# A change to a kernel

A Trainium2 kernel in Tile for eight cores. Each change is traced through the code before it is run; then its result is given, and at the end why.

## The inputs

From the reference program:

~~~python
kernel_name = 'mk_xattn_ffn_d1_seqx_r4_f18d63'
~~~

The reference program's inputs, by name, type and shape, before any split over the cores:

~~~text
x: bfloat16 [32, 112, 256]
ctx_1024: bfloat16 [32, 375, 256]
L0_xattn_ln_l_w: bfloat16 [256]
L0_xattn_ln_l_b: bfloat16 [256]
L0_xattn_ln_c_w: bfloat16 [256]
L0_xattn_ln_c_b: bfloat16 [256]
L0_xattn_Wq: bfloat16 [256, 1024]
L0_xattn_Wkv: bfloat16 [256, 2048]
L0_xattn_Wo: bfloat16 [1024, 256]
L0_xattn_bo: bfloat16 [256]
L0_ffn_w1_w: bfloat16 [1024, 256]
L0_ffn_w1_s: bfloat16 [1024]
L0_ffn_w2_w: bfloat16 [1024, 256]
L0_ffn_w2_s: bfloat16 [1024]
L0_ffn_h1_w: bfloat16 [1024, 1024]
L0_ffn_h1_s: bfloat16 [1024]
L0_ffn_h2_w: bfloat16 [1024, 1024]
L0_ffn_h2_s: bfloat16 [1024]
L0_ffn_w3_w: bfloat16 [256, 1024]
L0_ffn_w3_s: bfloat16 [256]
~~~

## The kernel

This version passes the check below.

~~~python
import concourse.bass as bass
import concourse.tile as tile
from concourse import mybir
from concourse.masks import make_identity
from concourse.kernels.custom_comms.mesh import tile_mesh_allgather_device
BF = mybir.dt.bfloat16
F32 = mybir.dt.float32
ACT = mybir.ActivationFunctionType
ALU = mybir.AluOpType
AX = mybir.AxisListType
PSUM = bass.MemoryType.PSUM
NB = 4
N = 112
S = 375
SP_ = 125
D = 256
H = 16
DH = 64
INNER = 1024
HID = 1024
EPS = 1e-5
CLIP = 11.0
GROUPS = [list(range(8))]
def input_shard_spec():
    b = (("core_a", "core_b", "hbm"), None, None)
    return {"x": b, "ctx_1024": b}
def kernel(tc, ins, outs):
    nc = tc.nc
    x, ctx = ins["x"], ins["ctx_1024"]
    Wq, Wkv, Wo = ins["L0_xattn_Wq"], ins["L0_xattn_Wkv"], ins["L0_xattn_Wo"]
    out = outs[0]
    with (
        tc.tile_pool(name="const", bufs=1) as cp,
        tc.tile_pool(name="work", bufs=2) as wp,
        tc.tile_pool(name="small", bufs=4) as sp,
        tc.tile_pool(name="ps_proj", bufs=3, space=PSUM) as pproj,
        tc.tile_pool(name="ps_s", bufs=2, space=PSUM) as pss,
        tc.tile_pool(name="ps_o", bufs=1, space=PSUM) as pso,
    ):
        ctx_sb = []
        for b in range(NB):
            ctx_t = cp.tile([SP_, 3, D], BF, name=f"ctx{b}")
            ctx_sb.append(ctx_t)
        x_sb = cp.tile([N, NB, D], BF, name="x_sb")
        wq = cp.tile([128, 2, INNER], BF, name="wq")
        wkv = cp.tile([128, 2, 2 * INNER], BF, name="wkv")
        wo = cp.tile([128, 8, D], BF, name="wo")
        vec_sb = cp.tile([40, 128], BF, name="vec_sb")
        bo_bc = cp.tile([N, D], BF, name="bo_bc")
        s3_bc = cp.tile([N, D], BF, name="s3_bc")
        nc.sync.dma_start(out=ctx_sb[0][:], in_=ctx[0].rearrange("(p j) d -> p j d", j=3))
        nc.sync.dma_start(out=x_sb[:], in_=x[:, :, :].rearrange("b n d -> n b d"))
        wkv_v = Wkv[:, :].rearrange("(k p) o -> p k o", p=128)
        nc.scalar.dma_start(out=wkv[:, :, 0:INNER], in_=wkv_v[:, :, 0:INNER])
        nc.scalar.dma_start(out=wq[:], in_=Wq[:, :].rearrange("(k p) o -> p k o", p=128))
        nc.scalar.dma_start(out=wkv[:, :, INNER:], in_=wkv_v[:, :, INNER:])
        row = 0
        vec_rows = {}
        for nm in ["L0_xattn_ln_c_w", "L0_xattn_ln_c_b", "L0_xattn_ln_l_w", "L0_xattn_ln_l_b",
                   "L0_ffn_w1_s", "L0_ffn_w2_s", "L0_ffn_h1_s", "L0_ffn_h2_s"]:
            n = ins[nm].shape[0] // 128
            nc.gpsimd.dma_start(out=vec_sb[row:row + n, :], in_=ins[nm][:].rearrange("(r p) -> r p", p=128))
            vec_rows[nm] = row
            row += n
        for b in range(1, NB):
            nc.sync.dma_start(out=ctx_sb[b][:], in_=ctx[b].rearrange("(p j) d -> p j d", j=3))
        nc.sync.dma_start(out=wo[:], in_=Wo[:, :].rearrange("(j p) o -> p j o", p=128))
        nc.sync.dma_start(out=bo_bc[:], in_=ins["L0_xattn_bo"][:].unsqueeze(0).to_broadcast([N, D]))
        nc.sync.dma_start(out=s3_bc[:], in_=ins["L0_ffn_w3_s"][:].unsqueeze(0).to_broadcast([N, D]))
        ident = cp.tile([128, 128], BF, name="ident")
        make_identity(nc, ident[:])
        nhalf = cp.tile([128, 4], F32, name="nhalf")
        nc.gpsimd.memset(nhalf[:], -0.5)
        vaug = [cp.tile([128, 3, H, DH + 1], BF, name=f"vaug{i}") for i in range(2)]
        for t in vaug:
            nc.gpsimd.memset(t[:, :, :, DH:DH + 1], 1.0)
        NPB = 4
        pbuf = [cp.tile([N, 4, 384], BF, name=f"pbuf{i}") for i in range(NPB)]
        ptb = [cp.tile([128, 12 * N + 16], BF, name=f"ptb{i}") for i in range(NPB)]
        for t in pbuf:
            nc.gpsimd.memset(t[:, :, S:384], 0.0)
        for t in ptb:
            nc.gpsimd.memset(t[:, 12 * N:], 0.0)
        def psum1(dt=F32, n=512):
            return pproj.tile([128, n], dt, name="pj")
        vps = psum1(BF, 1024)
        nc.tensor.transpose(vps[:, 0:40], vec_sb[:], ident[0:40, 0:40])
        vec = cp.tile([128, 40], F32, name="vec")
        nc.vector.tensor_copy(vec[:], vps[:, 0:40])
        def col(nm, k):
            r = vec_rows[nm] + k
            return vec[:, r:r + 1]
        w1T = cp.tile([128, 2, HID], BF, name="w1T")
        w2T = cp.tile([128, 2, HID], BF, name="w2T")
        h1T = cp.tile([128, 8, HID], BF, name="h1T")
        h2T = cp.tile([128, 8, HID], BF, name="h2T")
        w3T = cp.tile([128, 8, D], BF, name="w3T")
        def wt_pieces():
            for t, nm in ((w1T, "L0_ffn_w1_w"), (w2T, "L0_ffn_w2_w")):
                yield t[:], ins[nm][:, :]
            for t, nm in ((h1T, "L0_ffn_h1_w"), (h2T, "L0_ffn_h2_w")):
                for r in range(0, HID, 256):
                    yield t[:, :, r:r + 256], ins[nm][r:r + 256, :]
            yield w3T[:], ins["L0_ffn_w3_w"][:, :]
        pieces = list(wt_pieces())
        def load_piece():
            if pieces:
                o, i = pieces.pop(0)
                nc.sync.dma_start_transpose(out=o, in_=i)
        def ln_stats(src, rows, nt, mul, add, name):
            st = sp.tile([128, 4, 6], F32, name="st")
            mv = sp.tile([128, 4, 2], F32, name="mv")
            for j in range(nt):
                nc.vector.bn_stats(st[:rows, j, :], src(j))
                nc.vector.bn_aggr(mv[:rows, j, :], st[:rows, j, :])
            ve = sp.tile([128, 4], F32, name="ve")
            nc.gpsimd.tensor_scalar(ve[:rows, :nt], mv[:rows, 0:nt, 1], mul, add, ALU.mult, ALU.add)
            rs = sp.tile([128, 4], F32, name="rs")
            nc.gpsimd.tensor_tensor(rs[:rows, :nt], ve[:rows, :nt], nhalf[:rows, :nt], ALU.pow)
            nm = sp.tile([128, 4], F32, name="nm")
            nc.vector.scalar_tensor_tensor(nm[:rows, :nt], mv[:rows, 0:nt, 0], -1.0, rs[:rows, :nt], ALU.mult, ALU.mult)
            return rs, nm
        def ctx_prep(b):
            src = ctx_sb[b]
            rs, nm = ln_stats(lambda j: src[:, j, :], SP_, 3, 1.0, EPS, "c")
            z = wp.tile([SP_, 3, D], BF, name="cz")
            eng = nc.vector if b == 0 else nc.gpsimd
            for j in range(3):
                eng.tensor_scalar(z[:, j, :], src[:, j, :], rs[:SP_, j:j + 1], nm[:SP_, j:j + 1], ALU.mult, ALU.add)
            cT = wp.tile([128, 2, S], BF, name="cT")
            for k in range(2):
                tp = psum1(BF, 1024)
                for j in range(3):
                    nc.tensor.transpose(tp[:, j * SP_ + j:j * SP_ + j + SP_], z[:, j, k * 128:(k + 1) * 128], ident[0:SP_, 0:SP_])
                nc.vector.tensor_scalar(
                    cT[:, k, :].rearrange("p (j s) -> p j s", j=3),
                    tp[:, 0:378].rearrange("p (j s) -> p j s", j=3)[:, :, 0:SP_],
                    col("L0_xattn_ln_c_w", k), col("L0_xattn_ln_c_b", k), ALU.mult, ALU.add)
            return cT
        qT = cp.tile([128, 8, NB, N], BF, name="qT")
        xb = cp.tile([N, NB, D], F32, name="xb")
        def q_prep():
            rs, nm = ln_stats(lambda j: x_sb[:, j, :], N, NB, 1.0 + EPS, EPS * EPS, "q")
            z = wp.tile([N, NB, D], BF, name="xz")
            for j in range(NB):
                nc.vector.tensor_scalar(z[:, j, :], x_sb[:, j, :], rs[:N, j:j + 1], nm[:N, j:j + 1], ALU.mult, ALU.add)
            lT = wp.tile([128, 2, NB * N], BF, name="lT")
            for k in range(2):
                tp = psum1(BF, 1024)
                for j in range(NB):
                    nc.tensor.transpose(tp[:, j * N:(j + 1) * N], z[:, j, k * 128:(k + 1) * 128], ident[0:N, 0:N])
                nc.vector.tensor_scalar(lT[:, k, :], tp[:, 0:NB * N], col("L0_xattn_ln_l_w", k), col("L0_xattn_ln_l_b", k), ALU.mult, ALU.add)
            for m in range(8):
                ps = psum1()
                for k in range(2):
                    nc.tensor.matmul(ps[:, 0:NB * N], lhsT=wq[:, k, m * 128:(m + 1) * 128], rhs=lT[:, k, :], start=(k == 0), stop=(k == 1))
                nc.scalar.activation(qT[:, m, :, :].rearrange("p b n -> p (b n)"), ps[:, 0:NB * N], ACT.Copy, scale=DH ** -0.5)
            for j in range(NB):
                nc.gpsimd.tensor_tensor(xb[:, j, :], x_sb[:, j, :], bo_bc[:], ALU.add)
        x1 = cp.tile([N, NB, D], F32, name="x1")
        zT = cp.tile([128, 2, NB, N], BF, name="zT")
        gcount = [0]
        def attention(b, cT):
            kT = wp.tile([128, 8, S], BF, name="kT")
            va = vaug[b % 2]
            for m in range(8):
                ps = psum1()
                for k in range(2):
                    nc.tensor.matmul(ps[:, 0:S], lhsT=wkv[:, k, m * 128:(m + 1) * 128], rhs=cT[:, k, :], start=(k == 0), stop=(k == 1))
                nc.scalar.copy(kT[:, m, :], ps[:, 0:S])
            if b == 0:
                q_prep()
            rows = [128, 128, S - 256]
            for c in range(3):
                r = rows[c]
                for hf in range(2):
                    ps = psum1()
                    for k in range(2):
                        nc.tensor.matmul(ps[:r, :], lhsT=cT[:, k, c * 128:c * 128 + r], rhs=wkv[:, k, INNER + hf * 512:INNER + (hf + 1) * 512], start=(k == 0), stop=(k == 1))
                    nc.scalar.copy(va[:r, c, hf * 8:(hf + 1) * 8, 0:DH], ps[:r, :].rearrange("p (h d) -> p h d", d=DH))
            o_sb = wp.tile([N, INNER], BF, name="o_sb")
            for g in range(4):
                gi = gcount[0] % NPB
                gcount[0] += 1
                P, PT = pbuf[gi], ptb[gi]
                for pr in range(2):
                    m = g * 2 + pr
                    sps = pss.tile([N, 2, 512], F32, name="sps")
                    for hh in range(2):
                        nc.tensor.matmul(sps[:, hh, 0:S], lhsT=qT[hh * 64:(hh + 1) * 64, m, b, :], rhs=kT[hh * 64:(hh + 1) * 64, m, :], start=True, stop=True)
                    nmx = sp.tile([N, 2], F32, name="nmx")
                    nc.vector.tensor_reduce(nmx[:], sps[:, :, 0:S], axis=AX.X, op=ALU.max, negate=True)
                    bias = sp.tile([N, 2], F32, name="bias")
                    nc.vector.tensor_scalar(bias[:], nmx[:], -CLIP, CLIP, ALU.max, ALU.min)
                    low = sp.tile([N, 2], F32, name="low")
                    nc.scalar.activation(low[:], bias[:], ACT.Exp, bias=-CLIP)
                    for hh in range(2):
                        ph = P[:, pr * 2 + hh, 0:S]
                        nc.scalar.activation(ph, sps[:, hh, 0:S], ACT.Exp, bias=bias[:, hh:hh + 1])
                    for hh in range(2):
                        ph = P[:, pr * 2 + hh, 0:S]
                        nc.vector.tensor_scalar(ph, ph, 1.0, low[:, hh:hh + 1], ALU.min, ALU.max)
                nc.sync.dma_start_transpose(out=PT[:, 0:12 * N].rearrange("p (c n) -> p c n", n=N), in_=P[:].rearrange("p h s -> p (h s)"))
                load_piece()
                ops = pso.tile([128, 4, DH + 1], F32, name="ops")
                for hh in range(4):
                    for c in range(3):
                        r = rows[c]
                        o0 = (hh * 3 + c) * N
                        nc.tensor.matmul(ops[:, hh, :], lhsT=PT[:r, o0:o0 + 128], rhs=va[:r, c, g * 4 + hh, :], start=(c == 0), stop=(c == 2))
                rc = sp.tile([N, 4], F32, name="rc")
                nc.vector.reciprocal(rc[:], ops[:N, :, DH])
                nc.vector.tensor_tensor(
                    o_sb[:, g * 256:(g + 1) * 256].rearrange("p (h d) -> p h d", d=DH),
                    ops[:N, :, 0:DH], rc[:].unsqueeze(2).to_broadcast([N, 4, DH]), ALU.mult)
            oT = wp.tile([128, 8, N], BF, name="oT")
            nc.sync.dma_start_transpose(out=oT[:], in_=o_sb[:])
            ps = psum1()
            for j in range(8):
                nc.tensor.matmul(ps[:N, 0:D], lhsT=oT[:, j, :], rhs=wo[:, j, :], start=(j == 0), stop=(j == 7))
            nc.vector.tensor_tensor(x1[:, b, :], ps[:N, 0:D], xb[:, b, :], ALU.add)
            rs, nm = ln_stats(lambda j: x1[:, b, :], N, 1, 1.0, EPS, "f")
            z = wp.tile([N, D], BF, name="fz")
            nc.vector.tensor_scalar(z[:], x1[:, b, :], rs[:N, 0:1], nm[:N, 0:1], ALU.mult, ALU.add)
            tp = psum1(BF, 1024)
            for k in range(2):
                nc.tensor.transpose(tp[:, k * N:(k + 1) * N], z[:, k * 128:(k + 1) * 128], ident[0:N, 0:N])
            nc.vector.tensor_copy(zT[:, :, b, :], tp[:, 0:2 * N].rearrange("p (k n) -> p k n", k=2))
        T = 2 * N
        def ffn(half):
            zt = zT[:, :, half * 2:half * 2 + 2, :].rearrange("p k b n -> p k (b n)")
            hT = wp.tile([128, 8, T], BF, name="hT")
            for m in range(8):
                ps = psum1()
                for w, off in ((w1T, 0), (w2T, T)):
                    for k in range(2):
                        nc.tensor.matmul(ps[:, off:off + T], lhsT=w[:, k, m * 128:(m + 1) * 128], rhs=zt[:, k, :], start=(k == 0), stop=(k == 1))
                a = sp.tile([128, T], F32, name="sil")
                nc.scalar.activation(a[:], ps[:, 0:T], ACT.Silu, scale=col("L0_ffn_w1_s", m))
                nc.vector.scalar_tensor_tensor(hT[:, m, :], ps[:, T:2 * T], col("L0_ffn_w2_s", m), a[:], ALU.mult, ALU.mult)
            for w, nm in ((h1T, "L0_ffn_h1_s"), (h2T, "L0_ffn_h2_s")):
                h2 = wp.tile([128, 8, T], BF, name="hT")
                for m in range(8):
                    ps = psum1()
                    for k in range(8):
                        nc.tensor.matmul(ps[:, 0:T], lhsT=w[:, k, m * 128:(m + 1) * 128], rhs=hT[:, k, :], start=(k == 0), stop=(k == 7))
                    nc.scalar.activation(h2[:, m, :], ps[:, 0:T], ACT.Gelu, scale=col(nm, m))
                hT = h2
            y = wp.tile([N, 2, D], BF, name="y")
            for j in range(2):
                ps = psum1()
                for k in range(8):
                    nc.tensor.matmul(ps[:N, 0:D], lhsT=hT[:, k, j * N:(j + 1) * N], rhs=w3T[:, k, :], start=(k == 0), stop=(k == 7))
                t = sp.tile([N, D], F32, name="yt")
                nc.vector.tensor_tensor(t[:], ps[:N, 0:D], s3_bc[:], ALU.mult)
                nc.vector.tensor_tensor(y[:, j, :], t[:], x1[:, half * 2 + j, :], ALU.add)
            return y
        def gather(half, y):
            ev = cp.tile([N, 8, 2 * D], BF, name=f"ev{half}")
            tile_mesh_allgather_device(tc, ev[:], y[:].rearrange("p b d -> p (b d)"), "R p f -> S p R f", replica_groups=GROUPS)
            o = out[:, :, :].rearrange("(r b) n d -> n r b d", b=NB)
            for j in range(2):
                nc.sync.dma_start(out=o[:, :, half * 2 + j, :], in_=ev[:, :, j * D:(j + 1) * D])
        for b in range(NB):
            cT = ctx_prep(b)
            attention(b, cT)
        while pieces:
            load_piece()
        y0 = ffn(0)
        y1 = ffn(1)
        gather(0, y0)
        gather(1, y1)
~~~

## The check

Each version is built for the chip and then run in the instruction-level simulator with its race detector on. The run must end, and the outputs must be finite and agree with the reference within bounds. A version can fail by a data race, a semaphore race, a deadlock, NaN or inf, wrong values, a read of memory that it has not written, or a refusal by the build. The simulator fills memory that was never written with NaN and refuses most reads of bytes that still belong to an earlier tile. Tile gives a tile its slot at its first write; tiles of one tag take their slots in the order in which the code first writes them, while other ready work may be reordered; a deadlock over slots is found when the kernel is built.

## Change 1, to the kernel above

~~~diff
--- before.py
+++ after.py
@@ -37,10 +37,7 @@
         tc.tile_pool(name="ps_s", bufs=2, space=PSUM) as pss,
         tc.tile_pool(name="ps_o", bufs=1, space=PSUM) as pso,
     ):
-        ctx_sb = []
-        for b in range(NB):
-            ctx_t = cp.tile([SP_, 3, D], BF, name=f"ctx{b}")
-            ctx_sb.append(ctx_t)
+        ctx_sb = [cp.tile([SP_, 3, D], BF, name=f"ctx{b}") for b in range(NB)]
         x_sb = cp.tile([N, NB, D], BF, name="x_sb")
         wq = cp.tile([128, 2, INNER], BF, name="wq")
         wkv = cp.tile([128, 2, 2 * INNER], BF, name="wkv")
@@ -48,12 +45,24 @@
         vec_sb = cp.tile([40, 128], BF, name="vec_sb")
         bo_bc = cp.tile([N, D], BF, name="bo_bc")
         s3_bc = cp.tile([N, D], BF, name="s3_bc")
-        nc.sync.dma_start(out=ctx_sb[0][:], in_=ctx[0].rearrange("(p j) d -> p j d", j=3))
+        wkv_v = Wkv[:, :].rearrange("(k p) o -> p k o", p=128)
+        def load_ctx(b):
+            nc.sync.dma_start(out=ctx_sb[b][:], in_=ctx[b].rearrange("(p j) d -> p j d", j=3))
+        load_ctx(0)
+        nc.scalar.dma_start(out=wkv[:, :, 0:INNER], in_=wkv_v[:, :, 0:INNER])
         nc.sync.dma_start(out=x_sb[:], in_=x[:, :, :].rearrange("b n d -> n b d"))
-        wkv_v = Wkv[:, :].rearrange("(k p) o -> p k o", p=128)
-        nc.scalar.dma_start(out=wkv[:, :, 0:INNER], in_=wkv_v[:, :, 0:INNER])
         nc.scalar.dma_start(out=wq[:], in_=Wq[:, :].rearrange("(k p) o -> p k o", p=128))
-        nc.scalar.dma_start(out=wkv[:, :, INNER:], in_=wkv_v[:, :, INNER:])
+        load_ctx(1)
+        nc.sync.dma_start(out=wkv[:, :, INNER:], in_=wkv_v[:, :, INNER:])
+        load_ctx(2)
+        load_ctx(3)
+        nc.sync.dma_start(out=wo[:], in_=Wo[:, :].rearrange("(j p) o -> p j o", p=128))
+        nc.sync.dma_start(out=bo_bc[:], in_=ins["L0_xattn_bo"][:].unsqueeze(0).to_broadcast([N, D]))
+        nc.sync.dma_start(out=s3_bc[:], in_=ins["L0_ffn_w3_s"][:].unsqueeze(0).to_broadcast([N, D]))
+        ident = cp.tile([128, 128], BF, name="ident")
+        make_identity(nc, ident[:])
+        nhalf = cp.tile([128, 4], F32, name="nhalf")
+        nc.gpsimd.memset(nhalf[:], -0.5)
         row = 0
         vec_rows = {}
         for nm in ["L0_xattn_ln_c_w", "L0_xattn_ln_c_b", "L0_xattn_ln_l_w", "L0_xattn_ln_l_b",
@@ -62,31 +71,24 @@
             nc.gpsimd.dma_start(out=vec_sb[row:row + n, :], in_=ins[nm][:].rearrange("(r p) -> r p", p=128))
             vec_rows[nm] = row
             row += n
-        for b in range(1, NB):
-            nc.sync.dma_start(out=ctx_sb[b][:], in_=ctx[b].rearrange("(p j) d -> p j d", j=3))
-        nc.sync.dma_start(out=wo[:], in_=Wo[:, :].rearrange("(j p) o -> p j o", p=128))
-        nc.sync.dma_start(out=bo_bc[:], in_=ins["L0_xattn_bo"][:].unsqueeze(0).to_broadcast([N, D]))
-        nc.sync.dma_start(out=s3_bc[:], in_=ins["L0_ffn_w3_s"][:].unsqueeze(0).to_broadcast([N, D]))
-        ident = cp.tile([128, 128], BF, name="ident")
-        make_identity(nc, ident[:])
-        nhalf = cp.tile([128, 4], F32, name="nhalf")
-        nc.gpsimd.memset(nhalf[:], -0.5)
         vaug = [cp.tile([128, 3, H, DH + 1], BF, name=f"vaug{i}") for i in range(2)]
-        for t in vaug:
-            nc.gpsimd.memset(t[:, :, :, DH:DH + 1], 1.0)
         NPB = 4
         pbuf = [cp.tile([N, 4, 384], BF, name=f"pbuf{i}") for i in range(NPB)]
         ptb = [cp.tile([128, 12 * N + 16], BF, name=f"ptb{i}") for i in range(NPB)]
-        for t in pbuf:
-            nc.gpsimd.memset(t[:, :, S:384], 0.0)
-        for t in ptb:
-            nc.gpsimd.memset(t[:, 12 * N:], 0.0)
+        def memsets():
+            for t in vaug:
+                nc.gpsimd.memset(t[:, :, :, DH:DH + 1], 1.0)
+            for t in pbuf:
+                nc.gpsimd.memset(t[:, :, S:384], 0.0)
+            for t in ptb:
+                nc.gpsimd.memset(t[:, 12 * N:], 0.0)
         def psum1(dt=F32, n=512):
             return pproj.tile([128, n], dt, name="pj")
-        vps = psum1(BF, 1024)
-        nc.tensor.transpose(vps[:, 0:40], vec_sb[:], ident[0:40, 0:40])
         vec = cp.tile([128, 40], F32, name="vec")
-        nc.vector.tensor_copy(vec[:], vps[:, 0:40])
+        def vec_prep():
+            vps = psum1(BF, 1024)
+            nc.tensor.transpose(vps[:, 0:40], vec_sb[:], ident[0:40, 0:40])
+            nc.vector.tensor_copy(vec[:], vps[:, 0:40])
         def col(nm, k):
             r = vec_rows[nm] + k
             return vec[:, r:r + 1]
@@ -95,19 +97,16 @@
         h1T = cp.tile([128, 8, HID], BF, name="h1T")
         h2T = cp.tile([128, 8, HID], BF, name="h2T")
         w3T = cp.tile([128, 8, D], BF, name="w3T")
-        def wt_pieces():
-            for t, nm in ((w1T, "L0_ffn_w1_w"), (w2T, "L0_ffn_w2_w")):
-                yield t[:], ins[nm][:, :]
-            for t, nm in ((h1T, "L0_ffn_h1_w"), (h2T, "L0_ffn_h2_w")):
-                for r in range(0, HID, 256):
-                    yield t[:, :, r:r + 256], ins[nm][r:r + 256, :]
-            yield w3T[:], ins["L0_ffn_w3_w"][:, :]
-        pieces = list(wt_pieces())
+        pieces = [(w1T[:], ins["L0_ffn_w1_w"][:, :]), (w2T[:], ins["L0_ffn_w2_w"][:, :])]
+        for t, nm in ((h1T, "L0_ffn_h1_w"), (h2T, "L0_ffn_h2_w")):
+            for r in range(0, HID, 256):
+                pieces.append((t[:, :, r:r + 256], ins[nm][r:r + 256, :]))
+        pieces.append((w3T[:], ins["L0_ffn_w3_w"][:, :]))
         def load_piece():
             if pieces:
                 o, i = pieces.pop(0)
                 nc.sync.dma_start_transpose(out=o, in_=i)
-        def ln_stats(src, rows, nt, mul, add, name):
+        def ln_stats(src, rows, nt, mul, add):
             st = sp.tile([128, 4, 6], F32, name="st")
             mv = sp.tile([128, 4, 2], F32, name="mv")
             for j in range(nt):
@@ -117,156 +116,269 @@
             nc.gpsimd.tensor_scalar(ve[:rows, :nt], mv[:rows, 0:nt, 1], mul, add, ALU.mult, ALU.add)
             rs = sp.tile([128, 4], F32, name="rs")
             nc.gpsimd.tensor_tensor(rs[:rows, :nt], ve[:rows, :nt], nhalf[:rows, :nt], ALU.pow)
+            return mv, rs
+        def ln_apply(eng, z, src, mv, rs, rows, nt):
+            if eng is nc.vector:
+                for j in range(nt):
+                    eng.tensor_scalar(z(j), src(j), mv[:rows, j, 0:1], rs[:rows, j:j + 1], ALU.subtract, ALU.mult)
+                return
             nm = sp.tile([128, 4], F32, name="nm")
-            nc.vector.scalar_tensor_tensor(nm[:rows, :nt], mv[:rows, 0:nt, 0], -1.0, rs[:rows, :nt], ALU.mult, ALU.mult)
-            return rs, nm
-        def ctx_prep(b):
+            eng.tensor_scalar(nm[:rows, :nt], mv[:rows, 0:nt, 0], -1.0, None, ALU.mult)
+            eng.tensor_tensor(nm[:rows, :nt], nm[:rows, :nt], rs[:rows, :nt], ALU.mult)
+            for j in range(nt):
+                eng.tensor_scalar(z(j), src(j), rs[:rows, j:j + 1], nm[:rows, j:j + 1], ALU.mult, ALU.add)
+        cz, cT = {}, {}
+        def ctx_ln(b):
             src = ctx_sb[b]
-            rs, nm = ln_stats(lambda j: src[:, j, :], SP_, 3, 1.0, EPS, "c")
-            z = wp.tile([SP_, 3, D], BF, name="cz")
-            eng = nc.vector if b == 0 else nc.gpsimd
-            for j in range(3):
-                eng.tensor_scalar(z[:, j, :], src[:, j, :], rs[:SP_, j:j + 1], nm[:SP_, j:j + 1], ALU.mult, ALU.add)
-            cT = wp.tile([128, 2, S], BF, name="cT")
+            mv, rs = ln_stats(lambda j: src[:, j, :], SP_, 3, 1.0, EPS)
+            cz[b] = wp.tile([SP_, 3, D], BF, name="cz")
+            ln_apply(nc.vector if b == 0 else nc.gpsimd, lambda j: cz[b][:, j, :], lambda j: src[:, j, :], mv, rs, SP_, 3)
+        def ctx_tr(b):
+            cT[b] = wp.tile([128, 2, S], BF, name="cT")
             for k in range(2):
                 tp = psum1(BF, 1024)
                 for j in range(3):
-                    nc.tensor.transpose(tp[:, j * SP_ + j:j * SP_ + j + SP_], z[:, j, k * 128:(k + 1) * 128], ident[0:SP_, 0:SP_])
+                    nc.tensor.transpose(tp[:, j * 126:j * 126 + SP_], cz[b][:, j, k * 128:(k + 1) * 128], ident[0:SP_, 0:SP_])
                 nc.vector.tensor_scalar(
-                    cT[:, k, :].rearrange("p (j s) -> p j s", j=3),
+                    cT[b][:, k, :].rearrange("p (j s) -> p j s", j=3),
                     tp[:, 0:378].rearrange("p (j s) -> p j s", j=3)[:, :, 0:SP_],
                     col("L0_xattn_ln_c_w", k), col("L0_xattn_ln_c_b", k), ALU.mult, ALU.add)
-            return cT
         qT = cp.tile([128, 8, NB, N], BF, name="qT")
         xb = cp.tile([N, NB, D], F32, name="xb")
-        def q_prep():
-            rs, nm = ln_stats(lambda j: x_sb[:, j, :], N, NB, 1.0 + EPS, EPS * EPS, "q")
-            z = wp.tile([N, NB, D], BF, name="xz")
-            for j in range(NB):
-                nc.vector.tensor_scalar(z[:, j, :], x_sb[:, j, :], rs[:N, j:j + 1], nm[:N, j:j + 1], ALU.mult, ALU.add)
-            lT = wp.tile([128, 2, NB * N], BF, name="lT")
+        xz = cp.tile([N, NB, D], BF, name="xz")
+        lT = cp.tile([128, 2, NB * N], BF, name="lT")
+        def q_ln():
+            mv, rs = ln_stats(lambda j: x_sb[:, j, :], N, NB, 1.0 + EPS, EPS * EPS)
+            ln_apply(nc.vector, lambda j: xz[:, j, :], lambda j: x_sb[:, j, :], mv, rs, N, NB)
+        def q_tr():
             for k in range(2):
                 tp = psum1(BF, 1024)
                 for j in range(NB):
-                    nc.tensor.transpose(tp[:, j * N:(j + 1) * N], z[:, j, k * 128:(k + 1) * 128], ident[0:N, 0:N])
+                    nc.tensor.transpose(tp[:, j * N:(j + 1) * N], xz[:, j, k * 128:(k + 1) * 128], ident[0:N, 0:N])
                 nc.vector.tensor_scalar(lT[:, k, :], tp[:, 0:NB * N], col("L0_xattn_ln_l_w", k), col("L0_xattn_ln_l_b", k), ALU.mult, ALU.add)
-            for m in range(8):
-                ps = psum1()
-                for k in range(2):
-                    nc.tensor.matmul(ps[:, 0:NB * N], lhsT=wq[:, k, m * 128:(m + 1) * 128], rhs=lT[:, k, :], start=(k == 0), stop=(k == 1))
-                nc.scalar.activation(qT[:, m, :, :].rearrange("p b n -> p (b n)"), ps[:, 0:NB * N], ACT.Copy, scale=DH ** -0.5)
+        def q_unit(m):
+            ps = psum1()
+            for k in range(2):
+                nc.tensor.matmul(ps[:, 0:NB * N], lhsT=wq[:, k, m * 128:(m + 1) * 128], rhs=lT[:, k, :], start=(k == 0), stop=(k == 1))
+            nc.vector.tensor_scalar(qT[:, m, :, :].rearrange("p b n -> p (b n)"), ps[:, 0:NB * N], DH ** -0.5, None, ALU.mult)
+        def xb_prep():
             for j in range(NB):
                 nc.gpsimd.tensor_tensor(xb[:, j, :], x_sb[:, j, :], bo_bc[:], ALU.add)
         x1 = cp.tile([N, NB, D], F32, name="x1")
         zT = cp.tile([128, 2, NB, N], BF, name="zT")
-        gcount = [0]
-        def attention(b, cT):
-            kT = wp.tile([128, 8, S], BF, name="kT")
-            va = vaug[b % 2]
-            for m in range(8):
-                ps = psum1()
-                for k in range(2):
-                    nc.tensor.matmul(ps[:, 0:S], lhsT=wkv[:, k, m * 128:(m + 1) * 128], rhs=cT[:, k, :], start=(k == 0), stop=(k == 1))
-                nc.scalar.copy(kT[:, m, :], ps[:, 0:S])
-            if b == 0:
-                q_prep()
-            rows = [128, 128, S - 256]
-            for c in range(3):
-                r = rows[c]
-                for hf in range(2):
-                    ps = psum1()
-                    for k in range(2):
-                        nc.tensor.matmul(ps[:r, :], lhsT=cT[:, k, c * 128:c * 128 + r], rhs=wkv[:, k, INNER + hf * 512:INNER + (hf + 1) * 512], start=(k == 0), stop=(k == 1))
-                    nc.scalar.copy(va[:r, c, hf * 8:(hf + 1) * 8, 0:DH], ps[:r, :].rearrange("p (h d) -> p h d", d=DH))
-            o_sb = wp.tile([N, INNER], BF, name="o_sb")
-            for g in range(4):
-                gi = gcount[0] % NPB
-                gcount[0] += 1
-                P, PT = pbuf[gi], ptb[gi]
-                for pr in range(2):
-                    m = g * 2 + pr
-                    sps = pss.tile([N, 2, 512], F32, name="sps")
-                    for hh in range(2):
-                        nc.tensor.matmul(sps[:, hh, 0:S], lhsT=qT[hh * 64:(hh + 1) * 64, m, b, :], rhs=kT[hh * 64:(hh + 1) * 64, m, :], start=True, stop=True)
-                    nmx = sp.tile([N, 2], F32, name="nmx")
-                    nc.vector.tensor_reduce(nmx[:], sps[:, :, 0:S], axis=AX.X, op=ALU.max, negate=True)
-                    bias = sp.tile([N, 2], F32, name="bias")
-                    nc.vector.tensor_scalar(bias[:], nmx[:], -CLIP, CLIP, ALU.max, ALU.min)
-                    low = sp.tile([N, 2], F32, name="low")
-                    nc.scalar.activation(low[:], bias[:], ACT.Exp, bias=-CLIP)
-                    for hh in range(2):
-                        ph = P[:, pr * 2 + hh, 0:S]
-                        nc.scalar.activation(ph, sps[:, hh, 0:S], ACT.Exp, bias=bias[:, hh:hh + 1])
-                    for hh in range(2):
-                        ph = P[:, pr * 2 + hh, 0:S]
-                        nc.vector.tensor_scalar(ph, ph, 1.0, low[:, hh:hh + 1], ALU.min, ALU.max)
-                nc.sync.dma_start_transpose(out=PT[:, 0:12 * N].rearrange("p (c n) -> p c n", n=N), in_=P[:].rearrange("p h s -> p (h s)"))
+        rows = [128, 128, S - 256]
+        kT, osb, oT, fz = {}, {}, {}, {}
+        def k_unit(b, m):
+            if m == 0:
+                kT[b] = wp.tile([128, 8, S], BF, name="kT")
+            ps = psum1()
+            for k in range(2):
+                nc.tensor.matmul(ps[:, 0:S], lhsT=wkv[:, k, m * 128:(m + 1) * 128], rhs=cT[b][:, k, :], start=(k == 0), stop=(k == 1))
+            nc.scalar.copy(kT[b][:, m, :], ps[:, 0:S])
+        def v_unit(b, c, hf):
+            r = rows[c]
+            ps = psum1()
+            for k in range(2):
+                nc.tensor.matmul(ps[:r, :], lhsT=cT[b][:, k, c * 128:c * 128 + r], rhs=wkv[:, k, INNER + hf * 512:INNER + (hf + 1) * 512], start=(k == 0), stop=(k == 1))
+            nc.scalar.copy(vaug[b % 2][:r, c, hf * 8:(hf + 1) * 8, 0:DH], ps[:r, :].rearrange("p (h d) -> p h d", d=DH))
+        sps, scl, bias = {}, {}, {}
+        def qk(i):
+            b, m = divmod(i, 8)
+            sps[i] = pss.tile([N, 2, 512], F32, name="sps")
+            for hh in range(2):
+                nc.tensor.matmul(sps[i][:, hh, 0:S], lhsT=qT[hh * 64:(hh + 1) * 64, m, b, :], rhs=kT[b][hh * 64:(hh + 1) * 64, m, :], start=True, stop=True)
+        def rowmax(i):
+            scl[i] = wp.tile([N, 2, S + 1], F32, name="scl")
+            mx = sp.tile([N, 2], F32, name="mx")
+            for hh in range(2):
+                nc.vector.tensor_scalar(scl[i][:, hh, 0:S], sps[i][:, hh, 0:S], -CLIP, None, ALU.max, ALU.max, accum_out=mx[:, hh:hh + 1])
+            bias[i] = sp.tile([N, 2], F32, name="bias")
+            nc.vector.tensor_scalar(bias[i][:], mx[:], CLIP, -1.0, ALU.min, ALU.mult)
+        def pgroup(i):
+            return (i // 2) % NPB
+        def exps(i):
+            P = pbuf[pgroup(i)]
+            for hh in range(2):
+                nc.scalar.activation(P[:, (i % 2) * 2 + hh, 0:S], scl[i][:, hh, 0:S], ACT.Exp, bias=bias[i][:, hh:hh + 1])
+        def clip(i):
+            P = pbuf[pgroup(i)][:, (i % 2) * 2:(i % 2) * 2 + 2, 0:S]
+            nc.vector.tensor_scalar(P, P, 1.0, None, ALU.min)
+            if i % 2:
+                g = pgroup(i)
+                nc.sync.dma_start_transpose(out=ptb[g][:, 0:12 * N].rearrange("p (c n) -> p c n", n=N), in_=pbuf[g][:].rearrange("p h s -> p (h s)"))
                 load_piece()
-                ops = pso.tile([128, 4, DH + 1], F32, name="ops")
-                for hh in range(4):
-                    for c in range(3):
-                        r = rows[c]
-                        o0 = (hh * 3 + c) * N
-                        nc.tensor.matmul(ops[:, hh, :], lhsT=PT[:r, o0:o0 + 128], rhs=va[:r, c, g * 4 + hh, :], start=(c == 0), stop=(c == 2))
-                rc = sp.tile([N, 4], F32, name="rc")
-                nc.vector.reciprocal(rc[:], ops[:N, :, DH])
-                nc.vector.tensor_tensor(
-                    o_sb[:, g * 256:(g + 1) * 256].rearrange("p (h d) -> p h d", d=DH),
-                    ops[:N, :, 0:DH], rc[:].unsqueeze(2).to_broadcast([N, 4, DH]), ALU.mult)
-            oT = wp.tile([128, 8, N], BF, name="oT")
-            nc.sync.dma_start_transpose(out=oT[:], in_=o_sb[:])
+        def pv(b, g):
+            PT, va = ptb[(b * 4 + g) % NPB], vaug[b % 2]
+            if g == 0:
+                osb[b] = wp.tile([N, INNER], BF, name="o_sb")
+            ops = pso.tile([128, 4, DH + 1], F32, name="ops")
+            for hh in range(4):
+                for c in range(3):
+                    r = rows[c]
+                    o0 = (hh * 3 + c) * N
+                    nc.tensor.matmul(ops[:, hh, :], lhsT=PT[:r, o0:o0 + 128], rhs=va[:r, c, g * 4 + hh, :], start=(c == 0), stop=(c == 2))
+            rc = sp.tile([N, 4], F32, name="rc")
+            nc.vector.reciprocal(rc[:], ops[:N, :, DH])
+            nc.vector.tensor_tensor(
+                osb[b][:, g * 256:(g + 1) * 256].rearrange("p (h d) -> p h d", d=DH),
+                ops[:N, :, 0:DH], rc[:].unsqueeze(2).to_broadcast([N, 4, DH]), ALU.mult)
+        def o_tr(b):
+            oT[b] = wp.tile([128, 8, N], BF, name="oT")
+            if b < NB - 1:
+                nc.sync.dma_start_transpose(out=oT[b][:], in_=osb[b][:])
+            else:
+                tp = psum1(BF, 1024)
+                for j in range(8):
+                    nc.tensor.transpose(tp[:, j * N:(j + 1) * N], osb[b][:, j * 128:(j + 1) * 128], ident[0:N, 0:N])
+                nc.vector.tensor_copy(oT[b][:].rearrange("p j n -> p (j n)"), tp[:, 0:8 * N])
+        def wo_ln(b):
             ps = psum1()
             for j in range(8):
-                nc.tensor.matmul(ps[:N, 0:D], lhsT=oT[:, j, :], rhs=wo[:, j, :], start=(j == 0), stop=(j == 7))
+                nc.tensor.matmul(ps[:N, 0:D], lhsT=oT[b][:, j, :], rhs=wo[:, j, :], start=(j == 0), stop=(j == 7))
             nc.vector.tensor_tensor(x1[:, b, :], ps[:N, 0:D], xb[:, b, :], ALU.add)
-            rs, nm = ln_stats(lambda j: x1[:, b, :], N, 1, 1.0, EPS, "f")
-            z = wp.tile([N, D], BF, name="fz")
-            nc.vector.tensor_scalar(z[:], x1[:, b, :], rs[:N, 0:1], nm[:N, 0:1], ALU.mult, ALU.add)
+            mv, rs = ln_stats(lambda j: x1[:, b, :], N, 1, 1.0, EPS)
+            fz[b] = wp.tile([N, D], BF, name="fz")
+            ln_apply(nc.vector if b == NB - 1 else nc.gpsimd, lambda j: fz[b][:], lambda j: x1[:, b, :], mv, rs, N, 1)
+        def z_tr(b):
             tp = psum1(BF, 1024)
             for k in range(2):
-                nc.tensor.transpose(tp[:, k * N:(k + 1) * N], z[:, k * 128:(k + 1) * 128], ident[0:N, 0:N])
+                nc.tensor.transpose(tp[:, k * N:(k + 1) * N], fz[b][:, k * 128:(k + 1) * 128], ident[0:N, 0:N])
             nc.vector.tensor_copy(zT[:, :, b, :], tp[:, 0:2 * N].rearrange("p (k n) -> p k n", k=2))
         T = 2 * N
-        def ffn(half):
-            zt = zT[:, :, half * 2:half * 2 + 2, :].rearrange("p k b n -> p k (b n)")
-            hT = wp.tile([128, 8, T], BF, name="hT")
-            for m in range(8):
-                ps = psum1()
-                for w, off in ((w1T, 0), (w2T, T)):
-                    for k in range(2):
-                        nc.tensor.matmul(ps[:, off:off + T], lhsT=w[:, k, m * 128:(m + 1) * 128], rhs=zt[:, k, :], start=(k == 0), stop=(k == 1))
-                a = sp.tile([128, T], F32, name="sil")
-                nc.scalar.activation(a[:], ps[:, 0:T], ACT.Silu, scale=col("L0_ffn_w1_s", m))
-                nc.vector.scalar_tensor_tensor(hT[:, m, :], ps[:, T:2 * T], col("L0_ffn_w2_s", m), a[:], ALU.mult, ALU.mult)
-            for w, nm in ((h1T, "L0_ffn_h1_s"), (h2T, "L0_ffn_h2_s")):
-                h2 = wp.tile([128, 8, T], BF, name="hT")
-                for m in range(8):
-                    ps = psum1()
-                    for k in range(8):
-                        nc.tensor.matmul(ps[:, 0:T], lhsT=w[:, k, m * 128:(m + 1) * 128], rhs=hT[:, k, :], start=(k == 0), stop=(k == 7))
-                    nc.scalar.activation(h2[:, m, :], ps[:, 0:T], ACT.Gelu, scale=col(nm, m))
-                hT = h2
-            y = wp.tile([N, 2, D], BF, name="y")
-            for j in range(2):
-                ps = psum1()
-                for k in range(8):
-                    nc.tensor.matmul(ps[:N, 0:D], lhsT=hT[:, k, j * N:(j + 1) * N], rhs=w3T[:, k, :], start=(k == 0), stop=(k == 7))
-                t = sp.tile([N, D], F32, name="yt")
-                nc.vector.tensor_tensor(t[:], ps[:N, 0:D], s3_bc[:], ALU.mult)
-                nc.vector.tensor_tensor(y[:, j, :], t[:], x1[:, half * 2 + j, :], ALU.add)
-            return y
-        def gather(half, y):
-            ev = cp.tile([N, 8, 2 * D], BF, name=f"ev{half}")
-            tile_mesh_allgather_device(tc, ev[:], y[:].rearrange("p b d -> p (b d)"), "R p f -> S p R f", replica_groups=GROUPS)
+        hA, hB, hC, raw, ys = {}, {}, {}, {}, {}
+        def f1_unit(f, m):
+            if m == 0:
+                hA[f] = wp.tile([128, 8, T], BF, name="hT")
+            zt = zT[:, :, f * 2:f * 2 + 2, :].rearrange("p k b n -> p k (b n)")
+            ps = psum1()
+            for w, off in ((w1T, 0), (w2T, T)):
+                for k in range(2):
+                    nc.tensor.matmul(ps[:, off:off + T], lhsT=w[:, k, m * 128:(m + 1) * 128], rhs=zt[:, k, :], start=(k == 0), stop=(k == 1))
+            a = sp.tile([128, T], F32, name="sil")
+            nc.scalar.activation(a[:], ps[:, 0:T], ACT.Tanh, scale=sh1[:, m:m + 1])
+            u = sp.tile([128, T], F32, name="silu")
+            nc.vector.scalar_tensor_tensor(u[:], a[:], 1.0, ps[:, 0:T], ALU.add, ALU.mult)
+            nc.vector.scalar_tensor_tensor(hA[f][:, m, :], ps[:, T:2 * T], sg[:, m:m + 1], u[:], ALU.mult, ALU.mult)
+        sh1 = cp.tile([128, 8], F32, name="sh1")
+        sg = cp.tile([128, 8], F32, name="sg")
+        def s_prep():
+            r1, r2 = vec_rows["L0_ffn_w1_s"], vec_rows["L0_ffn_w2_s"]
+            nc.gpsimd.tensor_scalar(sh1[:], vec[:, r1:r1 + 8], 0.5, None, ALU.mult)
+            nc.gpsimd.tensor_tensor(sg[:], sh1[:], vec[:, r2:r2 + 8], ALU.mult)
+        def mm8(w, src, m):
+            ps = psum1()
+            for k in range(8):
+                nc.tensor.matmul(ps[:, 0:T], lhsT=w[:, k, m * 128:(m + 1) * 128], rhs=src[:, k, :], start=(k == 0), stop=(k == 7))
+            return ps
+        def h1_raw(f, m):
+            if m == 0:
+                raw[f] = wp.tile([128, 8, T], F32, name="raw")
+            ps = mm8(h1T, hA[f], m)
+            nc.scalar.activation(raw[f][:, m, :], ps[:, 0:T], ACT.Copy, scale=col("L0_ffn_h1_s", m))
+        def h1_gelu(f, c):
+            if c == 0:
+                hB[f] = wp.tile([128, 8, T], BF, name="hT")
+            nc.scalar.activation(hB[f][:, 2 * c:2 * c + 2, :], raw[f][:, 2 * c:2 * c + 2, :], ACT.Gelu)
+        def h_unit(f, m, w, nm, src, dst):
+            if m == 0:
+                dst[f] = wp.tile([128, 8, T], BF, name="hT")
+            ps = mm8(w, src[f], m)
+            nc.scalar.activation(dst[f][:, m, :], ps[:, 0:T], ACT.Gelu, scale=col(nm, m))
+        def w3_unit(f, j):
+            if j == 0:
+                ys[f] = wp.tile([N, 2, D], BF, name="y")
+            ps = psum1()
+            for k in range(8):
+                nc.tensor.matmul(ps[:N, 0:D], lhsT=hC[f][:, k, j * N:(j + 1) * N], rhs=w3T[:, k, :], start=(k == 0), stop=(k == 7))
+            t = sp.tile([N, D], F32, name="yt")
+            nc.vector.tensor_tensor(t[:], ps[:N, 0:D], s3_bc[:], ALU.mult)
+            nc.vector.tensor_tensor(ys[f][:, j, :], t[:], x1[:, f * 2 + j, :], ALU.add)
+        def gather(f):
+            ev = cp.tile([N, 8, 2 * D], BF, name=f"ev{f}")
+            tile_mesh_allgather_device(tc, ev[:], ys[f][:].rearrange("p b d -> p (b d)"), "R p f -> S p R f", replica_groups=GROUPS)
             o = out[:, :, :].rearrange("(r b) n d -> n r b d", b=NB)
             for j in range(2):
-                nc.sync.dma_start(out=o[:, :, half * 2 + j, :], in_=ev[:, :, j * D:(j + 1) * D])
+                nc.sync.dma_start(out=o[:, :, f * 2 + j, :], in_=ev[:, :, j * D:(j + 1) * D])
+        fill = {}
+        def at(slot, fn, *a):
+            fill.setdefault(slot, []).append((fn, a))
+        for p in range(6):
+            at(p, k_unit, 0, p + 2)
+            at(p, q_unit, p + 2)
+        for c in range(3):
+            at(c + 1, v_unit, 0, c, 0)
+            at(c + 1, v_unit, 0, c, 1)
+        at(0, ctx_ln, 1)
+        at(2, ctx_tr, 1)
+        at(1, xb_prep)
+        at(1, s_prep)
+        for b in range(1, NB):
+            u = [(k_unit, (b, m)) for m in range(8)] + [(v_unit, (b, c, hf)) for c in range(3) for hf in range(2)]
+            sl = [3, 4, 4, 5, 5, 5, 6, 6, 6, 6, 7, 7, 7, 7] if b == 1 else [0, 0, 1, 1, 2, 2, 3, 3, 4, 4, 5, 5, 6, 6]
+            for (fn, a), s0 in zip(u, sl):
+                at((b - 1) * 8 + s0, fn, *a)
+            if b + 1 < NB:
+                at((b - 1) * 8 + 4, ctx_ln, b + 1)
+                at((b - 1) * 8 + 7, ctx_tr, b + 1)
         for b in range(NB):
-            cT = ctx_prep(b)
-            attention(b, cT)
-        while pieces:
-            load_piece()
-        y0 = ffn(0)
-        y1 = ffn(1)
-        gather(0, y0)
-        gather(1, y1)
+            for g in range(4):
+                at(8 * b + 2 * g + 4, pv, b, g)
+            at(8 * b + 10, o_tr, b)
+            if b < NB - 1:
+                at(8 * b + 13, wo_ln, b)
+                at(8 * b + 15, z_tr, b)
+        for m in range(8):
+            at(24 + m // 2, f1_unit, 0, m)
+        for m in range(8):
+            at(28 + m // 2, h1_raw, 0, m)
+        engines = {mybir.EngineType.PE, mybir.EngineType.Activation, mybir.EngineType.DVE, mybir.EngineType.Pool, mybir.EngineType.SP}
+        with tc.manual_schedule(engines=engines):
+            ctx_ln(0)
+            q_ln()
+            vec_prep()
+            ctx_tr(0)
+            q_tr()
+            memsets()
+            for m in range(2):
+                k_unit(0, m)
+                q_unit(m)
+                qk(m)
+            rowmax(0)
+            NS = 8 * NB
+            for i in range(NS):
+                exps(i)
+                if i + 1 < NS:
+                    rowmax(i + 1)
+                clip(i)
+                for fn, a in fill.get(i, []):
+                    fn(*a)
+                if i + 2 < NS:
+                    qk(i + 2)
+            while pieces:
+                load_piece()
+            for c in range(4):
+                h1_gelu(0, c)
+            pv(3, 2)
+            for m in range(2):
+                h_unit(0, m, h2T, "L0_ffn_h2_s", hB, hC)
+            pv(3, 3)
+            h_unit(0, 2, h2T, "L0_ffn_h2_s", hB, hC)
+            o_tr(3)
+            h_unit(0, 3, h2T, "L0_ffn_h2_s", hB, hC)
+            h_unit(0, 4, h2T, "L0_ffn_h2_s", hB, hC)
+            wo_ln(3)
+            for m in range(5, 8):
+                h_unit(0, m, h2T, "L0_ffn_h2_s", hB, hC)
+            w3_unit(0, 0)
+            z_tr(3)
+            w3_unit(0, 1)
+            gather(0)
+            for m in range(8):
+                f1_unit(1, m)
+            for m in range(8):
+                h_unit(1, m, h1T, "L0_ffn_h1_s", hA, hB)
+            for m in range(8):
+                h_unit(1, m, h2T, "L0_ffn_h2_s", hB, hC)
+            for j in range(2):
+                w3_unit(1, j)
+            gather(1)
~~~

### Trace

1. The hunks, in order.
 - Loads: `ctx_sb` becomes a list comprehension. The value half of `wkv` moves to the sync queue, and loads, identity and `nhalf` are reordered.
 - Constants: `memsets()` and `vec_prep()` become functions.
 - Layer norm: `ln_stats` returns `mv, rs`, and a new `ln_apply` has vector and gpsimd forms. `xz` and `lT` move from `wp` to `cp`.
 - Attention is cut into units. New `scl` [N, 2, S+1] F32 in `wp`; `mx` replaces `nmx`; `low` goes; `bias` stays.
 - FFN: Silu becomes Tanh with `sh1`, `sg` (in `cp`) and `silu` (in `sp`). New `raw` [128, 8, T] F32 in `wp`.
 - Driver: a `fill` table, and `tc.manual_schedule(engines=engines)` around everything, gathers included.

2. Are K and Q written before they are read? Setup does m = 0, 1. `at(p, k_unit, 0, p + 2)` does m = 2 at slot 0, up to m = 7 at slot 5. At i = 0, `qk(2)` runs after the fill of slot 0. For b = 1 the last `k_unit` is at slot 6, and `qk(8)` follows the fill of i = 6. For b = 2 the keys fall in slots 8 to 11, ahead of `qk(16)` at i = 14. Closed.

3. Do V and P agree? `v_unit(0, ...)` is at slots 1 to 3, and `pv(0,0)` at 4. Group g of batch b is transposed at i = 8b+2g+1 and consumed at 8b+2g+4. `vaug[0]` is rewritten for b = 2 at slots 12 to 14, after `pv(0,3)` at slot 10. For b = 3 it is slots 20 to 22, after `pv(1,3)` at 18. `ptb[0]` is rewritten at i = 9, after slot 4. The slots 32 and 34 that the loop never reaches are the explicit `pv(3,2)` and `pv(3,3)`; `o_tr(3)` is explicit too. `memsets()` precedes all of these reads, so the 16 tail columns are written.

4. Can program order block on a slot?
 - `sps` (2): `qk(i+2)` needs `rowmax(i)`, issued earlier.
 - `scl` (2): `rowmax(i+1)` needs `exps(i-1)`, earlier.
 - `cT`: `cT[2]` at slot 7 needs `cT[0]`, last read at slot 5; `cT[3]` at 15 needs `cT[1]`, last read at 7.
 - `kT`: `kT[2]` at 8 needs `qk(7)` at i = 5.
 - `hT` (2): `hC[0]` needs `hA[0]`, last read by `h1_raw(0,7)` at slot 31. `hA[1]` needs `hB[0]`, last read by `h_unit(0,7)`. `hB[1]` needs `hC[0]`, last read by `w3_unit(0,1)`. `hC[1]` needs `hA[1]`.
 Every release lies earlier in the code, so no cycle arises.

5. Is the softmax the same function? Before: exp(s + bias), then min 1 and max exp(bias − 11). Now `scl` = max(s, −11), whose exponential is max(exp(s+bias), exp(bias−11)). `mx` is at least −11, and `bias` = −min(mx, 11), which is the old clamp. Then min 1. Equal, provided `accum_out` reduces with the second `ALU.max`, as the line intends; the builder's rule is not printed.

6. Is the gate the same? silu(x·s1) = 0.5·s1·x·(1 + tanh(0.5·s1·x)). `u` = (tanh + 1)·x, and `sg` = 0.5·s1·s2. Equal. Each vector instruction takes one tensor input from PSUM (`ps`) and one from SBUF, which the Trainium skill's PSUM page allows. The gpsimd instructions read only SBUF, `vec`, `mv`, `x1` and `ctx_sb` among it.

7. PSUM. `pj` 3 banks, `sps` 2 × 2 banks, `ops` 1: eight in all. `o_tr(3)` writes 896 bf16 = 1792 B, inside one bank. In `ctx_tr`, `j * 126` equals the old `j * SP_ + j`. Closed.

8. Is each FFN weight present? Eleven pieces are issued at odd i, the last at i = 21. `f1_unit(0, 0)` is at slot 24, and `z_tr(1)` at 23. `hA[0]` is complete at slot 27, before `h1_raw` at 28. `sh1` is written at slot 1. Closed.

9. SBUF grows in `wp`: `scl` is 2·376·4 = 3008 B, `raw` is 8·224·4 = 7168 B, each times two. Is there room? `cp`, in bytes per partition:
 - ctx 6144, x_sb 2048, wq 4096, wkv 8192, wo 4096, vec_sb 256, bo_bc and s3_bc 1024, ident 256, nhalf 16: 26128.
 - vaug 12480, pbuf 12288, ptb 10880, vec 160: running total 61936.
 - w1T and w2T 8192, h1T and h2T 32768, w3T 4096: 106992.
 - qT 7168, xb 4096, xz 2048, lT 1792, x1 4096, zT 1792, sh1 and sg 64: 128048.
 - ev0 and ev1 16384: 144432.

10. `wp`, one set: cz 1536, cT 1500, kT 6000, o_sb 2048, oT 1792, fz 512, hT 3584, y 1024, scl 3008, raw 7168 = 28172. Two sets: 56344. `sp`, one set: st 96, mv 32, ve, rs, nm and rc 64, mx and bias 16, sil 896, silu 896, yt 1024 = 3024. Four sets: 12096. Sum: 144432 + 56344 + 12096 = 212872 B.

11. The Trainium skill's SBUF page gives 224 KiB less 16 KiB of descriptor scratch, about 208 KiB = 212992 B. Unpadded, 120 B remain. A tile's SBUF footprint is padded to 32 B per partition. That adds 16 for nhalf, 2·4 for cT, 2·16 for kT, and in `sp` 4·(4·16 + 2·24) = 448: together 504 B. The padded total is 213376 B, 384 B over. Anything the gather helper allocates would add to it.

12. What would spare it? Only `raw[0]` is ever created, because `h1_raw` is called with f = 0 alone. A pool that reserved just one `raw` slot would free 7168 B and the kernel would fit. But `wp` is declared `bufs=2`, and a tag shares `bufs` slots, so two are the plain reading. The same sum without `scl`, `raw`, `silu` and the small new tiles fits easily, with `xz` and `lT` counted at two slots in `wp`. Step 9's concern therefore stands.

13. The gathers inside the manual schedule: `ev0` and `ev1` have their own `cp` slots, and every transposing DMA precedes `gather(0)` in the code. The helper's semaphores are not printed, so nothing is held against them.

14. Weighing: dataflow, slot order, arithmetic and PSUM all close. The space total is over the limit by a few hundred bytes when padded, and that would be met first, at build. The doubt is whether the unused second `raw` slot is reserved and how exact the limit is. The forecast is a build refusal for lack of SBUF space.

Verdict before the run: the build refuses it (chance of passing: 42 in 100).

### Result

The version was refused by the build.

~~~text
ValueError: Not enough space for pool "small" with 12.25 kb per partition, max_allocated=0 in MemoryType.SB. There was 11.71875 kb per partition left
Pool allocated at kernel.py:42
~~~

## Trying a fix

Steps 9 to 12 found this: `small` needs 12.25 kb, 12544 B, step 11's padded four sets, and 12000 B remain, so 544 B are missing. Step 12's second `raw` slot is reserved though never used. Allocating `raw` from `cp`, with `bufs=1`, returns 7168 B.

~~~diff
--- before.py
+++ after.py
@@ -273,5 +273,5 @@
         def h1_raw(f, m):
             if m == 0:
-                raw[f] = wp.tile([128, 8, T], F32, name="raw")
+                raw[f] = cp.tile([128, 8, T], F32, name="raw")
             ps = mm8(h1T, hA[f], m)
             nc.scalar.activation(raw[f][:, m, :], ps[:, 0:T], ACT.Copy, scale=col("L0_ffn_h1_s", m))
~~~

`h1_raw` is called only with f = 0, so one slot serves every write and `h1_gelu` read, and no release is needed. The pools then leave 19168 B for the 12544 B of `small`, 6624 B spare. The refused build hid anything later: a space need of the gather helper, the `accum_out` maximum, or an ordering fault under `tc.manual_schedule`. The trace closed the data flow and slot order, so a pass is the likelier outcome. Chance of passing: 80 in 100.

The patched version passed the check.

The pass confirms that the pools fit once `raw` has one slot, and that nothing the refused build hid fails in the simulator; the patched version was not run on a chip. The 6624 B spare is arithmetic and was not printed. The patch cures the fault for the check. It gives up only a second slot that no instruction used; a separate pool with `bufs=1` would have served too, though untried.

## Why change 1 failed

The rule is Tile's: every tag of a pool claims `bufs` slots of its padded size in each partition, however many instances the code creates. `wp` has `bufs=2`, so `raw` claimed 14336 B for one instance. Before the change `raw`, `scl` and `silu` did not exist, and that absence left the room `small` needed. `cp` has `bufs=1`, one slot for the one instance.

On a chip. The build refuses this version, so no program exists and nothing reaches a chip.

The trace in hindsight. The forecast was right. Steps 10 to 12 decided it, with the second, unused `raw` slot as the cause.

Step 11 sums the printed tiles correctly, but its "384 B over" is not the real shortfall. The message gives 12544 − 12000 = 544 B; measured against 208 KiB, the other 160 B belong to nothing in the printed tiles. Step 1 is loose in saying that `tc.manual_schedule` goes "around everything": the block starts at `ctx_ln(0)`, and the first loads, `make_identity` and the `nhalf` memset stand before it. The forecast did not rest on that.

The refusal settles step 12's doubt: two `raw` slots are reserved. The patched version, which differs only in where `raw` lives, settles step 5's `accum_out` and step 13's gathers, which the trace left open, as far as the simulator goes.

To carry over. When a change adds tiles to any pool in a kernel that nearly fills SBUF, add up every tag as padded size times `bufs`, and check whether a large tile written once needs more than one slot.
